# A change to a kernel

A Trainium2 kernel in raw Bass. Each change is traced through the code before it is run; then its result is given, and at the end why.

## The inputs

From the reference program:

~~~python
kernel_name = 'mk_adj_ffn_d2_adj_r2_b71f40'
~~~

The reference program's inputs, by name, type and shape:

~~~text
x: float32 [32, 256, 128]
adj: float32 [32, 256, 256]
L0_gnn_w_se: float32 [3, 128]
L0_gnn_b_se: float32 [3]
L0_gnn_conv1_w: float32 [128, 128, 1]
L0_gnn_bn1_g: float32 [128]
L0_gnn_bn1_b: float32 [128]
L0_gnn_bn1_m: float32 [128]
L0_gnn_bn1_v: float32 [128]
L0_gnn_conv2_w: float32 [128, 128, 17]
L0_gnn_bn2_g: float32 [128]
L0_gnn_bn2_b: float32 [128]
L0_gnn_bn2_m: float32 [128]
L0_gnn_bn2_v: float32 [128]
L0_gnn_w_msg: float32 [128, 128]
L0_gnn_b_msg: float32 [128]
L0_gnn_w_ih: float32 [384, 256]
L0_gnn_b_ih: float32 [384]
L0_gnn_w_hh: float32 [384, 128]
L0_gnn_b_hh: float32 [384]
L0_ffn_W_in: float32 [128, 644]
L0_ffn_conv_w: float32 [384, 4]
L0_ffn_conv_b: float32 [384]
L0_ffn_dt_bias: float32 [4]
L0_ffn_A_log: float32 [4]
L0_ffn_D: float32 [4]
L0_ffn_norm_w: float32 [256]
L0_ffn_W_out: float32 [256, 128]
L0_ffn_W_lin: float32 [128, 128]
L0_ffn_b_lin: float32 [128]
L1_gnn_weight: float32 [128, 128]
L1_gnn_bias: float32 [128]
L1_ffn_router_w: float32 [8, 128]
L1_ffn_w1: float32 [8, 341, 128]
L1_ffn_w2: float32 [8, 128, 341]
L1_ffn_w3: float32 [8, 341, 128]
~~~

## The kernel

This version passes the check below. Parts that the changes do not touch are left out, as marked.

~~~python
from contextlib import ExitStack
import concourse.bass as bass
from concourse import mybir
F32 = mybir.dt.float32
F32R = mybir.dt.float32r
ACT = mybir.ActivationFunctionType
ALU = mybir.AluOpType
AX = mybir.AxisListType
P = 128
BS = 32
N = 256
T = 4
G = 2
S = T * P
STEPS = BS * N // S
NT = STEPS * T
EPS = 1e-5
class Step:
    def __init__(self, u, p, steps=STEPS, mod=2):
        self.u, self.p, self.t, self.steps, self.mod = u, p, mod * u + p, steps, mod
    def back(self, lag):
        q = self.p - lag
        return Step(self.u + q // self.mod, q % self.mod, self.steps, self.mod)
    def live(self):
        return not isinstance(self.t, int) or 0 <= self.t < self.steps
def run_steps(eng, body, lags, steps=STEPS, mod=2):
    head = lags // mod + 1
    for t in range(mod * head):
        body(Step(t // mod, t % mod, steps, mod))
    with eng.Fori(head, steps // mod) as u:
        for p in range(mod):
            body(Step(u, p, steps, mod))
    for t in range(steps, steps + lags):
        body(Step(t // mod, t % mod, steps, mod))
def need(eng, sem, count):
    if isinstance(count, int) and count <= 0:
        return
    eng.wait_ge(sem, count)
def hold(eng, sem, count):
    need(eng, sem, count)
    if not isinstance(count, int):
        eng.nop(nofuse=True)
class Pair:
    def __init__(self, hi, lo):
        self.hi, self.lo = hi, lo
    def __getitem__(self, k):
        return Pair(self.hi[k], self.lo[k])
def product(pe, out, lhsT, rhs, start, stop):
    pe.matmul(out, lhsT.hi, rhs.hi, start=start, stop=False)
    pe.matmul(out, lhsT.hi, rhs.lo, start=False, stop=False)
    return pe.matmul(out, lhsT.lo, rhs.hi, start=False, stop=stop)
class Phase:
    def __init__(self, nc, ctx, name):
        self.nc, self.ctx, self.name, self.sems = nc, ctx, name, []
        ctx.callback(self.clear)
    def clear(self):
        self.nc.clear_and_free_semaphores(self.sems)
        self.nc.all_engine_barrier()
    def sb(self, name, shape, dt=F32):
        return self.ctx.enter_context(self.nc.sbuf_tensor(self.name + name, shape, dt))
    def pair(self, name, shape):
        return Pair(self.sb(name + "_hi", shape, F32R), self.sb(name + "_lo", shape, F32R))
    def psum(self, name, shape):
        return self.ctx.enter_context(self.nc.psum_tensor(self.name + name, shape, F32))
    def sem(self, name):
        self.sems.append(self.nc.alloc_semaphore(name=self.name + name))
        return self.sems[-1]
def column(v):
    return v.rearrange("(p a) -> p a", a=1)
def spread(v, parts=P):
    return bass.AP(v.tensor, v.offset, [[0, parts]] + list(v.ap))
def layer_norm_stats(dve, X, s, stats, mv, stats_done, mv_done):
    for j in range(T):
        dve.bn_stats(stats[:, s.p, j, :], X[:, s.t * T + j, :]).then_inc(stats_done, 1)
    for j in range(T):
        hold(dve, stats_done, T * s.t + j + 1)
        dve.bn_aggr(mv[:, s.p, j, :], stats[:, s.p, j, :]).then_inc(mv_done, 1)
def layer_norm_rstd(pool, s, mv, veps, minus_half, rstd, mv_done, veps_done, rstd_done, xn_ready):
    need(pool, xn_ready, T * (s.t - 1))
    hold(pool, mv_done, T * (s.t + 1))
    pool.tensor_scalar(veps[:, s.p], mv[:, s.p, :, 1], EPS, None, ALU.add).then_inc(veps_done, 1)
    need(pool, veps_done, s.t + 1)
    pool.tensor_tensor(rstd[:, s.p], veps[:, s.p], minus_half[:], ALU.pow).then_inc(rstd_done, 1)
def layer_norm_apply(dve, X, s, xn, mv, rstd, rstd_done, xn_ready):
    need(dve, rstd_done, s.t + 1)
    for j in range(T):
        dve.tensor_scalar(xn[:, j, :], X[:, s.t * T + j, :], mv[:, s.p, j, 0:1], rstd[:, s.p, j:j + 1], ALU.subtract, ALU.mult).then_inc(xn_ready, 1)
def gnn_phase(nc, x_dram, adjT_dram, adj_dram, w, X, norm, eye):
    TAPS = 17
    EVEN, ODD = (TAPS + 1) // 2, TAPS // 2
    PAD = TAPS // 2
    M = N // 2
    MS = M + EVEN - 1
    MP = MS + 2
    INNER = slice(PAD // 2, PAD // 2 + M)
    ME = M + 2
    L0, R0, KD = 0, 32, 27
    with ExitStack() as ctx:
        ph = Phase(nc, ctx, "g_")
        sb, pair, sem = ph.sb, ph.pair, ph.sem
# ... lines 101 to 111 left out
        BN = {"g1": 0, "b1": 1, "m1": 2, "v1": 3, "g2": 4, "b2": 5, "m2": 6, "v2": 7}
        B_IH, B_HH = 8, 11
# ... lines 114 to 142 left out
        E = sb("E", [P, G, 2, N])
        Am = sb("Am", [P, G, 2, N])
        A = pair("A", [P, G, 2, N])
# ... lines 146 to 171 left out
        w_hi, w_split_first, w_split_rest = sem("w_hi"), sem("w_split_first"), sem("w_split_rest")
        consts, eye_in = sem("consts"), sem("eye_in")
        bn_ready = sem("bn_ready")
        x_in = [sem(f"x_in{p}") for p in range(2)]
# ... lines 176 to 189 left out
        nmp_done, nmp_hi, nmp_split = sem("nmp_done"), sem("nmp_hi"), sem("nmp_split")
        ghn_done, gh_ready, r_done, z_done, n_done = (sem(s) for s in ("ghn_done", "gh_ready", "r_done", "z_done", "n_done"))
        tr_ready, tz_ready, rg_ready, u_ready, tn_ready, d_ready, g_ready, hT_ready = (
            sem(s) for s in ("tr_ready", "tz_ready", "rg_ready", "u_ready", "tn_ready", "d_ready", "g_ready", "hT_ready"))
# ... lines 194 to 201 left out
        def _(sp):
            def body(s):
                if s.live():
                    hold(sp, mv_done, T * (s.t - 1))
                    sp.dma_start(X[:, bass.ts(s.t, T), :], x_dram[bass.ts(s.t, T)].rearrange("t p d -> p t d")).then_inc(x_in[s.p], 16)
                    if isinstance(s.t, int) and s.t == 0:
                        sp.dma_start(vecs[:], w["gnn_vecs"]).then_inc(vecs_in, 16)
                        sp.dma_start(lr_cols[:], w["lr_const"]).then_inc(consts, 16)
                        sp.dma_start(eye[:], w["eye"]).then_inc(eye_in, 16)
                    hold(sp, masked, s.t - 1)
# ... lines 212 to 218 left out
        def _(pool):
# ... lines 220 to 242 left out
            def body(s):
# ... lines 244 to 247 left out
                if isinstance(s.t, int) and s.t == 0:
                    pool.wait_ge(w_in[CONV2], 16)
                    taps = stages[CONV2][:].rearrange("p (k d) -> p k d", k=TAPS)
                    sums = tap_sums[:].rearrange("p (k d) -> p k d", k=EVEN)
                    pool.tensor_tensor(sums[:, 0:ODD], taps[:, 0:2 * ODD:2], taps[:, 1:2 * ODD:2], ALU.add).then_inc(sums_ready, 1)
                    pool.tensor_copy(sums[:, ODD], taps[:, 2 * ODD]).then_inc(sums_ready, 1)
                if a.live():
                    need(pool, t1_ready, a.t + 1)
# ... lines 256 to 272 left out
        def _(act):
# ... lines 274 to 276 left out
            def high_part(k):
                act.wait_ge(w_in[k], 16)
                act.activation(weights[k][0].hi[:], stages[k][:], ACT.Copy).then_inc(w_hi, 1)
            for k in range(FIRST):
                high_part(k)
            act.wait_ge(consts, 16)
            def body(s):
                b = s.back(1)
# ... lines 285 to 343 left out
                if b.live():
                    act.wait_ge(r_done, b.t + 1)
                    need(act, rg_ready, b.t)
                    act.activation(tr[:], p_r[:], ACT.Tanh, bias=scales[:, 4:5], scale=0.5).then_inc(tr_ready, 1)
                    act.wait_ge(z_done, b.t + 1)
                    need(act, g_ready, b.t)
                    act.activation(tz[:], p_z[:], ACT.Tanh, bias=scales[:, 5:6], scale=0.5).then_inc(tz_ready, 1)
# ... lines 351 to 363 left out
        def _(dve):
            def body(s):
# ... lines 366 to 425 left out
                if a.live():
                    dve.wait_ge(msg_done, a.t + 1)
                    need(dve, msg_hi_f, 2 * a.t)
                    if first:
                        dve.wait_ge(loaded, 16)
                        dve.wait_ge(consts, 16)
                        dve.wait_ge(bn_ready, 11)
                    bb = b_msg[:].rearrange("p (a d) -> p a d", a=1).broadcast_to([P, T, P])
# ... lines 434 to 485 left out
        def _(pe):
            pe.wait_ge(eye_in, 16)
            def body(s):
                b, c = s.back(1), s.back(2)
                first = isinstance(b.t, int) and b.t == 0
                def distances(q):
                    pe.wait_ge(right_ready, q.t + 1)
                    need(pe, x_updated, q.t - 1)
                    need(pe, v_ready, 2 * q.t)
                    for g in range(G):
                        for a in range(2):
                            m0 = g * N + a * P
                            last = pe.matmul(p_dist[:, g, a, :], left[L0:L0 + KD, m0:m0 + P], right[:, g * N:(g + 1) * N], start=True, stop=True)
                    last.then_inc(dist_done, 1)
                if first:
# ... lines 501 to 538 left out
                if b.live():
# ... lines 540 to 543 left out
                    xb = xs[:, b.p]
                    product(pe, p_n[:], w_hh[:, 2 * P:3 * P], xb, True, True).then_inc(ghn_done, 1)
                    product(pe, p_r[:], w_hh[:, 0:P], xb, True, False)
                    product(pe, p_z[:], w_hh[:, P:2 * P], xb, True, False)
                if s.live():
                    pe.wait_ge(x_split, s.t + 1)
# ... lines 550 to 553 left out
                    need(pe, nmp_split, s.t)
                    product(pe, p_lr[0:64, :], w_lr[:, :], xb, True, True).then_inc(lr_done, 1)
                    product(pe, p_conv1[:], conv1[:, :], xb, True, True).then_inc(conv1_done, 1)
                    need(pe, v_ready, 2 * s.t)
                    for j in range(T):
                        last = product(pe, p_msg[:, j * P:(j + 1) * P], xb[:, j * P:(j + 1) * P], w_msg[:, :], True, True)
                    last.then_inc(msg_done, 1)
                if b.live():
                    pe.wait_ge(xc_split, b.t + 1)
                    pe.wait_ge(nmp_split, b.t + 1)
                    for k, (bank, done) in enumerate(((p_r, r_done), (p_z, z_done), (p_n, n_done))):
                        if bank is p_n:
                            pe.wait_ge(gh_ready, b.t + 1)
                        product(pe, bank[:], w_ih[:, k * P:(k + 1) * P], xc[:, :], bank is p_n, False)
                        product(pe, bank[:], w_ih[:, (3 + k) * P:(4 + k) * P], nm[:, :], False, True).then_inc(done, 1)
                if s.live() and not (isinstance(s.t, int) and s.t == 0):
                    distances(s)
            run_steps(pe, body, 2)
HEADS = 4
HD = 64
DI = HEADS * HD
DS = 64
XBC = DI + 2 * DS
TAPS = 4
DT, NEG_CUM = 0, 1
def mamba_weights(nc, ctx, w):
    shapes = {
        "w_in": ([P, DI + XBC], w["W_in_zx"]),
        "w_outT": ([P, DI], w["W_outT"]),
        "w_lin": ([P, P], w["W_lin"]),
        "vecs": ([P, 3 * TAPS + 3 + 2], w["mamba_vecs"]),
        "D": ([P, 2], w["D"]),
        "never": ([P, P], w["never"]),
        "b_lin": ([P, P], spread(w["b_lin"])),
    }
    return {name: (ctx.enter_context(nc.sbuf_tensor("m_" + name, shape, F32)), src) for name, (shape, src) in shapes.items()}
def mamba_phase(nc, w, next_weights, X, XT, table, norm, inv, cum_dram, eye):
    SILU, DEC, W_LAG, Y_LAG, GATED, OUT, UPDATE = 1, 1, 2, 2, 3, 4, 5
    NB = 3 * P
    SEQ_ROWS = P - HEADS
    DECS = G * HEADS + 1
    with ExitStack() as ctx:
        ph = Phase(nc, ctx, "m_")
        sb, sem = ph.sb, ph.sem
        w_in, w_outT, w_lin, vecs, D, never, b_lin = (next_weights[name][0] for name in ("w_in", "w_outT", "w_lin", "vecs", "D", "never", "b_lin"))
        w_dt = sb("w_dt", [P, SEQ_ROWS + P])
        per_row = sb("per_row", [P, 2])
        A_pos = sb("A_pos", [P, 1])
        ones_row = sb("ones_row", [P, N])
        dt_, dA, cum_ = (sb(s, [P, N]) for s in ("dt", "dA", "cum_rows"))
        w_out = sb("w_out", [P, 2, P])
        minus_half, ones, eps = sb("minus_half", [P, T]), sb("ones", [P, 1]), sb("eps", [P, 1])
        cum = sb("cum", [P, 2, HEADS, S])
        late = sb("late", [P, 2, HEADS, G, P])
        c_ = sb("c", [P, 2, 3, G, N])
        xs = sb("xs", [P, 3, 2, S])
        zs = sb("zs", [P, 3, 2, S])
        Bt, Ct = sb("Bt", [DS, 2, S]), sb("Ct", [DS, 2, S])
        xdt = sb("xdt", [P, 2, T, DI])
        dec = sb("dec", [P, G, HEADS, NB])
        W = sb("W", [P, 2, G, HEADS, NB])
        skip = sb("skip", [P, 2, P])
        y2 = sb("y2", [P, 2, 2, S])
        sq = sb("sq", [P, 2, S])
        sqs = sb("sqs", [P, S])
        ms, rs = sb("ms", [P, 2, T]), sb("rs", [P, 2, T])
        stats = sb("stats", [P, T, 6])
        xn = y2[:].rearrange("p a k s -> p (a k s)")[:, 0:3 * S].rearrange("p (b t d) -> p b t d", b=3, t=T)
        logs, rough, vr, vrr = (sqs[:, k * P:(k + 1) * P].rearrange("p (k t) -> p k t", k=2) for k in range(4))
        absu, e_, l_, u_ = (sq[:, k // 2, k % 2 * N:(k % 2 + 1) * N] for k in range(4))
        p_x = ph.psum("p_x", [P, 3, S])
        p_zY = ph.psum("p_zY", [P, 2, S])
        p_hG = ph.psum("p_hG", [P, 2, S])
        p_o = ph.psum("p_o", [P, S])
        p_xh = p_hG[:].rearrange("p a b -> p (a b)").rearrange("p (t d) -> p t d", t=T)
        p_ss = p_zY[:, 0, 0:T]
        p_xT = [p_hG[:, 0], p_hG[:, 1], p_zY[:, 0]]
        p_w2 = p_zY[:, 1, 0:2 * P].rearrange("p (k d) -> p k d", k=2)
        p_dt = p_o[:, 0:N]
        p_turned = [bank.rearrange("p (c d) -> p c d", c=2) for bank in (p_hG[:, 0, 0:N], p_o[:, N:2 * N])]
        names = ("cleared rows_in next_loaded eps_ready ones_ready logs_done rough_done chain inv_ready xn_ready xT_done XT_ready dt_done A_ready "
                 "abs_ready e_ready l_ready u_ready dt_ready dA_ready cum_ready turned_done table_ready written "
                 "consts w2_done w2_ready x_done first_tap taps z_done zs_ready xs_ready B_ready C_ready xh_done xdt_ready G_done "
                 "masked first_late late_biased late_ready dec_ready W_ready Y_done y2_ready sq_ready sqs_ready ss_done ms_ready rs_ready out_done biased x_updated skip_ready stats_done mv_done")
        q = {s: sem(s) for s in names.split()}
        cum_in = [sem(f"cum_in{p}") for p in range(2)]
        block = ctx.enter_context(nc.Block())
        END = STEPS + UPDATE
        triangle = never[:].rearrange("p (a b l) -> p a b l", a=1, b=1).broadcast_to([P, HEADS, G, P])
        def live(s):
            return 0 <= s < STEPS
        def late_bias(s):
            return table[:, s * T + 1:s * T + T:2, NEG_CUM].rearrange("p g (h a) -> p h g a", a=1).broadcast_to([P, HEADS, G, P])
        @block.sync
        def _(sp):
            sp.dma_start(per_row[:], w["dt_rows"]).then_inc(q["rows_in"], 16)
            sp.wait_ge(q["cleared"], 1)
            sp.dma_start(w_dt[:, SEQ_ROWS:P], w["W_dt"]).then_inc(q["rows_in"], 16)
            for dst, src in next_weights.values():
                sp.dma_start(dst[:], src).then_inc(q["next_loaded"], 16)
            sp.wait_ge(q["cum_ready"], 1)
            sp.dma_start(cum_dram.rearrange("h (j l) -> j h l", l=N), cum_[:]).then_inc(q["written"], 16)
            sp.wait_ge(q["next_loaded"], 16 * len(next_weights))
            sp.wait_ge(q["written"], 16)
            for s in range(STEPS):
                need(sp, q["dec_ready"], DECS * (s - 1))
                sp.dma_start(cum[:, s % 2], cum_dram[:, s * S:(s + 1) * S].partition_broadcast(P)).then_inc(cum_in[s % 2], 16)
        @block.gpsimd
        def _(pool):
            pool.memset(eps[:], EPS).then_inc(q["eps_ready"], 1)
            pool.memset(w_dt[:], 0.0).then_inc(q["cleared"], 1)
            pool.memset(ones_row[:], 1.0).then_inc(q["ones_ready"], 1)
            pool.memset(minus_half[:], -0.5).then_inc(q["consts"], 1)
            pool.memset(ones[:], 1.0).then_inc(q["consts"], 1)
            pool.wait_ge(q["consts"], 2)
            pool.wait_ge(q["next_loaded"], 16 * len(next_weights))
            pool.wait_ge(q["xn_ready"], NT)
            bb = b_lin[:].rearrange("p (a d) -> p a d", a=1).broadcast_to([P, 2, P])
            for i in range(END):
                s, o = i, i - OUT
                if live(o):
                    pool.wait_ge(q["sq_ready"], o + 1)
                    need(pool, q["ss_done"], o)
                    pool.tensor_tensor(sqs[:], sq[:, 0], sq[:, 1], ALU.add).then_inc(q["sqs_ready"], 1)
                if live(s):
                    pool.wait_ge(cum_in[s % 2], 16 * (s // 2 + 1))
                    rows = cum[:, s % 2].rearrange("p h (g b l) -> p h g b l", g=G, b=2)
                    pool.tensor_tensor(rows[:, :, :, 0], rows[:, :, :, 0], triangle, ALU.add).then_inc(q["masked"], 1)
                    if s:
                        pool.wait_ge(q["table_ready"], 4)
                        pool.tensor_tensor(late[:, s % 2], rows[:, :, :, 1], late_bias(s), ALU.add).then_inc(q["late_biased"], 1)
                        pool.wait_ge(q["late_biased"], s)
                        pool.tensor_tensor(late[:, s % 2], late[:, s % 2], triangle, ALU.add).then_inc(q["late_ready"], 1)
                    for half in range(2):
                        xt = X[:, s * T + 2 * half:s * T + 2 * half + 2, :]
                        pool.tensor_tensor(xt, xt, bb, ALU.add).then_inc(q["biased"], 1)
                if live(o):
                    need(pool, q["x_updated"], T * (o - 1))
                    pool.wait_ge(q["ms_ready"], o + 1)
                    pool.tensor_tensor(rs[:, o % 2], ms[:, o % 2], minus_half[:], ALU.pow).then_inc(q["rs_ready"], 1)
        @block.scalar
        def _(act):
            act.preload_act_table_set("natural_log_exp_and_others")
            act.wait_ge(q["eps_ready"], 1)
            act.activation(logs[:], norm[:, 0:3:2], ACT.Ln, bias=eps[:, 0:1]).then_inc(q["logs_done"], 1)
            act.wait_ge(q["logs_done"], 1)
            act.activation(rough[:], logs[:], ACT.Exp, scale=-0.5).then_inc(q["rough_done"], 1)
            act.wait_ge(q["rows_in"], 16 * 2)
            act.activation(A_pos[:], per_row[:, 1:2], ACT.Exp).then_inc(q["A_ready"], 1)
            def first_taps(s):
                for k in range(3):
                    act.wait_ge(q["x_done"], 3 * s + k + 1)
                    last_tap = k * TAPS + TAPS - 1
                    act.activation(c_[:, s % 2, k], p_x[:, k].rearrange("p (g n) -> p g n", g=G), ACT.Identity, scale=vecs[:, last_tap:last_tap + 1],
                                   bias=vecs[:, 3 * TAPS + k:3 * TAPS + k + 1]).then_inc(q["first_tap"], 1)
            for s in range(STEPS):
                act.wait_ge(q["xT_done"], s + 1)
                act.activation(XT[:, s * S:(s + 1) * S], p_xT[s % 3], ACT.Copy).then_inc(q["XT_ready"], 1)
            act.wait_ge(q["dt_done"], 1)
            act.activation(absu[:], p_dt, ACT.Abs, bias=per_row[:, 0:1]).then_inc(q["abs_ready"], 1)
            act.wait_ge(q["abs_ready"], 1)
            act.activation(e_[:], absu[:], ACT.Exp, scale=-1.0).then_inc(q["e_ready"], 1)
            act.wait_ge(q["e_ready"], 1)
            act.activation(l_[:], e_[:], ACT.Ln, bias=1.0).then_inc(q["l_ready"], 1)
            act.wait_ge(q["next_loaded"], 16 * len(next_weights))
            first_taps(0)
            act.wait_ge(q["w2_done"], 1)
            for k in range(2):
                act.activation(w_out[:, k, :], p_w2[:, k], ACT.Copy, scale=vecs[:, 15 + k:16 + k]).then_inc(q["w2_ready"], 1)
            pieces = table[:].rearrange("p (j c) k h -> p k c j h", c=2)
            act.wait_ge(q["turned_done"], 1)
            for c in range(2):
                act.activation(pieces[:, DT, c], p_turned[DT][:, c].rearrange("p (j h) -> p j h", h=HEADS), ACT.Copy).then_inc(q["table_ready"], 1)
            act.preload_act_table(ACT.Silu)
            for i in range(END):
                s, d, y, o = i, i - DEC, i - GATED, i - OUT
                if live(d):
                    cc = c_[:, d % 2].rearrange("p k g n -> p k (g n)")
                    act.wait_ge(q["taps"], 9 * (d + 1))
                    need(act, q["Y_done"], d - 2)
                    need(act, q["xh_done"], d - 2)
                    act.activation(xs[:, d % 3], cc[:, 0:2], ACT.Silu).then_inc(q["xs_ready"], 1)
                    need(act, q["G_done"], d - 1)
                    act.activation(Bt[:, d % 2], cc[0:DS, 2], ACT.Silu).then_inc(q["B_ready"], 1)
                    act.activation(Ct[:, d % 2], cc[DS:P, 2], ACT.Silu).then_inc(q["C_ready"], 1)
                if live(s):
                    need(act, q["C_ready"], s - 1)
                    if s:
                        first_taps(s)
                    act.wait_ge(q["z_done"], s + 1)
                    need(act, q["y2_ready"], s - 2)
                    act.activation(zs[:, s % 3], p_zY[:], ACT.Silu).then_inc(q["zs_ready"], 1)
                if live(o):
                    act.wait_ge(q["ss_done"], o + 1)
                    need(act, q["rs_ready"], o - 1)
                    act.activation(ms[:, o % 2], p_ss, ACT.Identity, scale=1.0 / DI, bias=eps[:, 0:1]).then_inc(q["ms_ready"], 1)
                if d == 0:
                    act.wait_ge(q["turned_done"], 2)
                    for c in range(2):
                        act.activation(pieces[:, NEG_CUM, c], p_turned[NEG_CUM][:, c].rearrange("p (j h) -> p j h", h=HEADS), ACT.Copy, scale=-1.0).then_inc(q["table_ready"], 1)
                if live(d):
                    act.wait_ge(q["table_ready"], 4)
                    act.wait_ge(q["masked"], d + 1)
                    need(act, q["W_ready"], 2 * d)
                    for g in range(G):
                        for h in range(HEADS):
                            act.activation(dec[:, g, h, 0:N], cum[:, d % 2, h, g * N:(g + 1) * N], ACT.Exp,
                                           bias=table[:, d * T + 2 * g, NEG_CUM, h:h + 1]).then_inc(q["dec_ready"], 1)
                    act.wait_ge(q["first_late"], 2)
                    need(act, q["late_ready"], d)
                    act.activation(dec[:, :, :, N:NB], late[:, d % 2].rearrange("p h g l -> p g h l"), ACT.Exp).then_inc(q["dec_ready"], 1)
                if live(y):
                    need(act, q["sqs_ready"], y)
                    act.wait_ge(q["y2_ready"], y + 1)
                    act.activation(sq[:], y2[:, y % 2], ACT.Square).then_inc(q["sq_ready"], 1)
        @block.vector
        def _(dve):
            dve.wait_ge(q["eps_ready"], 1)
            dve.wait_ge(q["rough_done"], 1)
            dve.scalar_tensor_tensor(out=vr[:], in0=norm[:, 0:3:2], scalar=EPS, in1=rough[:], op0=ALU.add, op1=ALU.mult).then_inc(q["chain"], 1)
            dve.wait_ge(q["chain"], 1)
            dve.scalar_tensor_tensor(out=vrr[:], in0=vr[:], scalar=-0.5, in1=rough[:], op0=ALU.mult, op1=ALU.mult).then_inc(q["chain"], 1)
            dve.wait_ge(q["chain"], 2)
            dve.scalar_tensor_tensor(out=inv[:], in0=vrr[:], scalar=1.5, in1=rough[:], op0=ALU.add, op1=ALU.mult).then_inc(q["inv_ready"], 1)
            dve.wait_ge(q["inv_ready"], 1)
            for s in range(STEPS):
                need(dve, q["xT_done"], s - 2)
                for j in range(T):
                    t = s * T + j
                    dve.tensor_scalar(xn[:, s % 3, j, :], X[:, t, :], norm[:, 1, t:t + 1], inv[:, 1, t:t + 1], ALU.subtract, ALU.mult).then_inc(q["xn_ready"], 1)
            def later_taps(s):
                for tap in range(TAPS - 1):
                    shift = TAPS - 1 - tap
                    for k in range(3):
                        if tap == 0:
                            dve.wait_ge(q["first_tap"], 3 * s + k + 1)
                        else:
                            dve.wait_ge(q["taps"], 9 * s + 3 * (tap - 1) + k + 1)
                        out = c_[:, s % 2, k, :, shift:]
                        x = p_x[:, k].rearrange("p (g n) -> p g n", g=G)[:, :, 0:N - shift]
                        dve.scalar_tensor_tensor(out=out, in0=x, scalar=vecs[:, k * TAPS + tap:k * TAPS + tap + 1], in1=out, op0=ALU.mult, op1=ALU.add).then_inc(q["taps"], 1)
            dve.wait_ge(q["next_loaded"], 16 * len(next_weights))
            for k in range(2):
# ... lines 797 to 809 left out
            for i in range(END):
                s, d, v, y, u = i, i - DEC, i - W_LAG, i - GATED, i - UPDATE
                if live(y):
                    dve.wait_ge(q["Y_done"], y + 1)
                    dve.wait_ge(q["zs_ready"], y + 1)
                    need(dve, q["out_done"], y - 1)
                    need(dve, q["sq_ready"], y - 1)
                    dve.tensor_tensor(y2[:, y % 2], p_zY[:], zs[:, y % 3], ALU.mult).then_inc(q["y2_ready"], 1)
                if live(v):
                    dve.wait_ge(q["dec_ready"], DECS * (v + 1))
                    dve.wait_ge(q["G_done"], v + 1)
                    need(dve, q["Y_done"], v - 1)
                    for g in range(G):
                        gm = p_hG[:, g, 0:NB].rearrange("p (a n) -> p a n", a=1).broadcast_to([P, HEADS, NB])
                        dve.tensor_tensor(W[:, v % 2, g], dec[:, g], gm, ALU.mult).then_inc(q["W_ready"], 1)
                if live(u):
                    dve.wait_ge(q["rs_ready"], u + 1)
                    dve.wait_ge(q["biased"], 2 * (u + 1))
                    dve.wait_ge(q["out_done"], u + 1)
                    for j in range(T):
# ... lines 830 to 840 left out
                if live(d):
                    dve.wait_ge(q["table_ready"], 2)
                    dve.wait_ge(q["xh_done"], d + 1)
                    need(dve, q["Y_done"], d - 1)
                    dt = table[:, d * T:(d + 1) * T, DT].rearrange("p t (h a) -> p t h a", a=1).broadcast_to([P, T, HEADS, HD])
                    dve.tensor_tensor(xdt[:, d % 2].rearrange("p t (h e) -> p t h e", h=HEADS), p_xh.rearrange("p t (h e) -> p t h e", h=HEADS), dt, ALU.mult).then_inc(q["xdt_ready"], 1)
                if d == 0:
                    dve.wait_ge(cum_in[0], 16)
# ... lines 849 to 854 left out
        def _(pe):
            def x_product(s):
                xT = XT[:, s * S:(s + 1) * S]
                for k in range(3):
                    pe.matmul(p_x[:, k], w_in[:, DI + k * P:DI + (k + 1) * P], xT, start=True, stop=True).then_inc(q["x_done"], 1)
            for i in range(STEPS + 1):
                s, b = i, i - 1
# ... lines 862 to 877 left out
            for k in range(2):
                last = pe.matmul(p_w2[:, k], w_outT[:, k * P:(k + 1) * P], w_lin[:], start=True, stop=True)
            last.then_inc(q["w2_done"], 1)
            pe.wait_ge(q["w2_ready"], 2)
            pe.wait_ge(q["XT_ready"], STEPS)
            for k in range(2):
                last = pe.matmul(p_zY[:, k], w_in[:, k * P:(k + 1) * P], XT[:, 0:S], start=True, stop=True)
            last.then_inc(q["z_done"], 1)
            def turn(src, k):
                for c in range(2):
                    last = pe.transpose(p_turned[k][:, c], src[:, c * P:(c + 1) * P], eye[:])
                last.then_inc(q["turned_done"], 1)
            pe.wait_ge(q["dt_ready"], 1)
            turn(dt_, DT)
            pe.wait_ge(q["consts"], 2)
            for i in range(END):
                s, d, v, o = i, i - DEC, i - Y_LAG, i - OUT
                if live(s) and s:
                    xT = XT[:, s * S:(s + 1) * S]
                    need(pe, q["taps"], 9 * s)
                    need(pe, q["first_tap"], 3 * s)
                    x_product(s)
                    if s == 1:
                        pe.wait_ge(q["cum_ready"], 1)
                        turn(cum_, NEG_CUM)
                    need(pe, q["zs_ready"], s)
                    need(pe, q["y2_ready"], s - 2)
                    for k in range(2):
                        last = pe.matmul(p_zY[:, k], w_in[:, k * P:(k + 1) * P], xT, start=True, stop=True)
                    last.then_inc(q["z_done"], 1)
                if live(o):
                    need(pe, q["x_updated"], T * o)
                    pe.wait_ge(q["y2_ready"], o + 1)
                    for j in range(T):
                        for k in range(2):
                            last = pe.matmul(p_o[:, j * P:(j + 1) * P], y2[:, o % 2, k, j * P:(j + 1) * P], w_out[:, k, :], start=k == 0, stop=k == 1)
                    last.then_inc(q["out_done"], 1)
                    pe.wait_ge(q["zs_ready"], min(s + 1, STEPS))
                    need(pe, q["y2_ready"], min(s - 2, STEPS))
                    pe.wait_ge(q["sqs_ready"], o + 1)
                    for j in range(T):
                        last = pe.matmul(p_ss[:, j:j + 1], sqs[:, j * P:(j + 1) * P], ones[:], start=True, stop=True)
                    last.then_inc(q["ss_done"], 1)
                if live(d):
                    if d == 0:
                        pe.wait_ge(q["table_ready"], 2)
                    need(pe, q["W_ready"], 2 * d)
                    pe.wait_ge(q["xs_ready"], d + 1)
                    for j in range(T):
                        for k in range(2):
                            last = pe.transpose(p_xh[:, j, k * P:(k + 1) * P], xs[:, d % 3, k, j * P:(j + 1) * P], eye[:])
                    last.then_inc(q["xh_done"], 1)
                if live(v):
                    pe.wait_ge(q["zs_ready"], min(s + 1, STEPS))
                    need(pe, q["y2_ready"], v)
                    if live(o):
                        pe.wait_ge(q["ms_ready"], o + 1)
                    pe.wait_ge(q["W_ready"], 2 * (v + 1))
                    pe.wait_ge(q["xdt_ready"], v + 1)
                    pe.wait_ge(q["xs_ready"], v + 1)
                    pe.wait_ge(q["skip_ready"], 2)
                    for g in range(G):
                        for h in range(HEADS):
                            k, p0 = h // 2, h % 2 * HD
                            hs = slice(h * HD, (h + 1) * HD)
                            l0 = g * N
                            pe.matmul(p_zY[p0:p0 + HD, k, l0:l0 + N], skip[:, k, p0:p0 + HD], xs[:, v % 3, k, l0:l0 + N], start=True, stop=False)
                            pe.matmul(p_zY[p0:p0 + HD, k, l0:l0 + N], xdt[:, v % 2, 2 * g, hs], W[:, v % 2, g, h, 0:N], start=False, stop=False)
                            last = pe.matmul(p_zY[p0:p0 + HD, k, l0 + P:l0 + N], xdt[:, v % 2, 2 * g + 1, hs], W[:, v % 2, g, h, N:NB], start=False, stop=True)
                    last.then_inc(q["Y_done"], 1)
                if live(d):
                    pe.wait_ge(q["xdt_ready"], d + 1)
                    pe.wait_ge(q["B_ready"], d + 1)
                    pe.wait_ge(q["C_ready"], d + 1)
                    for g in range(G):
                        l0 = g * N
                        pe.matmul(p_hG[:, g, 0:N], Bt[:, d % 2, l0:l0 + P], Ct[:, d % 2, l0:l0 + N], start=True, stop=True)
                        last = pe.matmul(p_hG[:, g, N:NB], Bt[:, d % 2, l0 + P:l0 + N], Ct[:, d % 2, l0 + P:l0 + N], start=True, stop=True)
                    last.then_inc(q["G_done"], 1)
BF16 = mybir.dt.bfloat16
I32 = mybir.dt.int32
EX = 8
TOPK = 2
H = 341
HP = H + 1
CH = [(0, P), (P, P), (2 * P, H - 2 * P)]
PASS = NT + EX
RUN = PASS - 1
SLOTS = TOPK * RUN
REGION = PASS * P
QUAD = 4
SPARE = PASS - NT
ROWS = EX * REGION + SPARE * P
NOWHERE = 1 << 20
RES, XN, ROW = 0, P + 4, 2 * P + 4
HOME, GATE = (P, P + 2), (P + 1, P + 3)
def expert_weights(nc, ctx):
    def pair(name, shape):
        return Pair(*(ctx.enter_context(nc.sbuf_tensor(f"{name}_{part}", shape, F32R)) for part in ("hi", "lo")))
    w2 = ctx.enter_context(nc.sbuf_tensor("w2", [P, len(CH), EX, P], F32))
    return pair("w1", [P, EX, HP]), pair("w3", [P, EX, HP]), w2
def dispatch_phase(nc, w, X, norm, dinv, rows, source, words, filled, pad_at, nothing, experts, adjT_dram, sorted_dram, eye):
    ADJ = 5
    XS, AGG, OUT = 0, 1, 2
    NORM2 = OUT + 1
    TURN2, COPY2, LOG, TAKE = OUT + 2, OUT + 3, OUT + 3, OUT + 4
    GROUP = 2
    TG = GROUP * T
    PICK, DEST = TAKE, TAKE + 1
    KE = TOPK * EX
    END = STEPS + DEST + 1
    w1, w3, w2 = experts
    with ExitStack() as ctx:
        ph = Phase(nc, ctx, "c_")
        sb, sem = ph.sb, ph.sem
        weight, bias = sb("weight", [P, P]), sb("bias", [P, P])
        router, rev = sb("router", [P, EX]), sb("rev", [P, EX])
        before, ones = sb("before", [P, P]), sb("ones", [P, P])
        slot_no = sb("slot_no", [P, PASS])
        bases = sb("bases", [P, KE])
        restart = sb("restart", [P, KE, TG + 1])
        token_i = sb("token_i", [P, NT], I32)
        dest = sb("dest", [P, TOPK, NT], I32)
# ... lines 1001 to 1028 left out
        names = ("w_in bias_in picks_in early cleared bases_in carried logs1_done rough1_done norm1_ready stats2_done mv2_done logs_done rough_done "
                 "scale_ready shift_ready xs_ready agg_done aggT_ready out_done biased updated "
                 "xn2_ready xT2_done xT2_ready log_done log_ready chain gaps_ready ex_ready ranked dest_ready gates_ready "
                 "w_hi w_split scattered nothing_ready counted padded tokens_in")
        q = {s: sem(s) for s in names.split()}
        adjT_in = [sem(f"adjT_in{p}") for p in range(ADJ)]
        w_loaded = [sem(f"w_loaded{k}") for k in range(3)]
        block = ctx.enter_context(nc.Block(no_gpsimd_drain=True))
        weights = [(w["w1T"], w1), (w["w3T"], w3)]
        raw = [wk.lo[:, :, 0:H].bitcast(F32) for _, wk in weights]
        W_STEP = (STEPS, STEPS + 2)
        def live(s):
            return 0 <= s < STEPS
        def group(s):
            n, half = divmod(s, GROUP)
            return (n, half) if live(s) else (None, None)
        def pad_run(eng, experts_):
            for e in experts_:
                at = eng.value_load(pad_at[0:1, e:e + 1], min_val=0, max_val=EX * REGION - P)
                eng.dma_start(sorted_dram[0][bass.ds(at, P)], nothing[:]).then_inc(q["padded"], 16)
        @block.sync
        def _(sp):
            def load(i):
                sp.dma_start(adjT[:, i % ADJ], adjT_dram[i * G:(i + 1) * G].rearrange("g (a m) n -> m g a n", m=P)).then_inc(adjT_in[i % ADJ], 16)
# ... lines 1053 to 1078 left out
        def _(pool):
# ... lines 1080 to 1090 left out
            for i in range(END + 1):
                for s in range(2 * i, min(2 * i + 2, STEPS)):
                    pool.wait_ge(q["xs_ready"], T * (i + 1))
                    tt = slice(s * T, (s + 1) * T)
                    pool.tensor_tensor(rows[:, tt, RES:RES + P], X[:, tt, :], bb, ALU.add).then_inc(q["biased"], 1)
                if i == 2:
                    for part_ in (w1.hi, w1.lo, w3.hi, w3.lo):
# ... lines 1098 to 1112 left out
        def _(act):
# ... lines 1114 to 1118 left out
            for i in range(END):
# ... lines 1120 to 1136 left out
                if live(s):
                    need(act, q["agg_done"], s - 1)
                    act.wait_ge(q["norm1_ready"], 2)
                    for j in range(T):
                        t = s * T + j
                        act.activation(xs[:, s % 2, j], X[:, t], ACT.Identity, bias=shift1[:, t:t + 1], scale=scale1[:, t:t + 1]).then_inc(q["xs_ready"], 1)
                if i in W_STEP:
                    n = W_STEP.index(i)
# ... lines 1145 to 1166 left out
        def _(dve):
            count_ = [0]
            def then(ins):
                count_[0] += 1
                ins.then_inc(q["chain"], 1)
                dve.wait_ge(q["chain"], count_[0])
            def wide(v):
                return v.rearrange("p (t a) -> p t a", a=1).broadcast_to(full)
# ... lines 1175 to 1182 left out
            for i in range(END):
                u, c = i - OUT, i - NORM2
                if live(c):
                    dve.wait_ge(q["rough_done"], c + 1)
# ... lines 1187 to 1192 left out
                if live(u):
                    dve.wait_ge(q["biased"], u + 1)
                    dve.wait_ge(q["out_done"], u + 1)
                    for j in range(T):
# ... lines 1197 to 1258 left out
            def per_expert(v):
                return v.rearrange("p (a e) -> p a e", a=1).broadcast_to(by_slot)
# ... lines 1261 to 1277 left out
        def _(pe):
            pe.wait_ge(q["early"], 1)
            for i in range(END):
                o, a, e, f = i - OUT, i - AGG, i - TURN2, i - LOG
                if live(o):
                    if o == 0:
# ... lines 1284 to 1286 left out
                    for j in range(T):
                        last = pe.matmul(p_out[o % 2][:, j * P:(j + 1) * P], aggT[:, o % 2, j * P:(j + 1) * P], weight[:], start=True, stop=True)
                    last.then_inc(q["out_done"], 1)
                if live(a):
                    need(pe, q["aggT_ready"], a - 1)
                    pe.wait_ge(adjT_in[a % ADJ], 16 * (a // ADJ + 1))
                    pe.wait_ge(q["xs_ready"], T * (a + 1))
                    for g in range(G):
                        for h in range(2):
# ... lines 1296 to 1304 left out
                if n is not None and half == GROUP - 1:
                    need(pe, q["dest_ready"], 2 * n)
                    pe.wait_ge(q["carried"], n + 1)
                    pe.matmul(p_rank[:].rearrange("p a b -> p (a b)"), ones[:], upto[:, n % 2].rearrange("p a b -> p (a b)"), start=True, stop=False)
                    pe.matmul(p_rank[:, :, 0:TG], before[:], hot[:, n % 2, :, 1:TG + 1], start=False, stop=True).then_inc(q["ranked"], 1)
                if live(f):
                    need(pe, q["log_ready"], f)
                    pe.wait_ge(q["xT2_ready"], f + 1)
                    for j in range(T):
                        last = pe.matmul(p_log[:, j, :], xT2[:, f % 2, j * P:(j + 1) * P], router[:], start=True, stop=True)
                    last.then_inc(q["log_done"], 1)
def expert_phase(nc, source, words, filled, pad_at, nothing, experts, sorted_dram, out_dram, eye):
    XG, D3 = 12, 3
    TURN, TURN_G, DOWN = 2, 2, 4
    DRAIN = TURN + DOWN
    TICKS = SLOTS + (TOPK - 1) * DRAIN
    with ExitStack() as ctx:
        ph = Phase(nc, ctx, "e_")
        sb, pair, sem = ph.sb, ph.pair, ph.sem
# ... lines 1324 to 1334 left out
        x_in, scattered = ([sem(f"{n}{p}") for p in range(XG)] for n in ("x_in", "scattered"))
        block = ctx.enter_context(nc.Block(no_gpsimd_drain=True))
        def live(t):
            return 0 <= t < TICKS and t % (RUN + DRAIN) < RUN
        def upto(t):
            return sum(live(v) for v in range(t + 1))
        def turns(t):
            return sum(live(v + TURN) or live(v - TURN_G) for v in range(-TURN, t + 1))
        def slot(t):
            o = upto(t) - 1
            return o // RUN, o % RUN, o % XG, o // XG
        def sends(p, slots):
            return len(range(p, slots, XG))
# ... lines 1348 to 1370 left out
        def _(pool):
            for t in filter(live, range(TICKS)):
                k, _u, b, _n = slot(t)
                pool.wait_ge(q["y_ready"], upto(t))
                home = bass.IndirectOffsetOnAxis(ap=xg[:, b, HOME[k]:HOME[k] + 1].bitcast(I32), axis=0)
                if k:
                    sent = pool.indirect_dma_start(out_dram, home, xg[:, b, RES:RES + P], None, bounds_check=NT * P - 1, oob_is_err=False)
                else:
                    sent = pool.indirect_dma_start(sorted_dram[1], home, xg[:, b], None, bounds_check=ROWS - 1, oob_is_err=False)
                sent.then_inc(scattered[b], 16)
            for p in range(XG):
                pool.wait_ge(scattered[p], 16 * sends(p, SLOTS))
        @block.scalar
        def _(act):
            act.preload_act_table(ACT.Silu)
            act.wait_ge(q["p_g_clear"], 2)
            for i in range(-TURN, TICKS + TURN_G):
                a, c = i + TURN, i - TURN_G
                if live(i):
                    need(act, q["g_ready"], upto(i - 2))
                    act.wait_ge(q["h1_done"], upto(i))
                    act.activation(sl[:, i % 2], p_h1[i % 2][:, 0:HP], ACT.Silu).then_inc(q["sl_ready"], 1)
                if live(c):
                    need(act, q["y_done"], upto(c - D3))
# ... lines 1395 to 1423 left out
        def _(pe):
            pe.wait_ge(q["p_g_clear"], 2)
            up_word, down_word = pe.alloc_register("up_word"), pe.alloc_register("down_word")
            def expert_of(word, t):
                k, u, _b, _n = slot(t)
                if u % QUAD == 0:
                    pe.reg_load(word, words[0:1, k, u // QUAD:u // QUAD + 1])
                return pe.snap((pe.snap(word) // EX ** (u % QUAD)) % EX, min_val=0, max_val=EX - 1)
            for i in range(-TURN, TICKS + DOWN):
                a, c, d = i + TURN, i - TURN_G, i - DOWN
                if live(i):
# ... lines 1435 to 1437 left out
                    for bank, wk, done in ((p_h1, w1, "h1_done"), (p_h3, w3, "h3_done")):
                        rhs = Pair(wk.hi[:].rearrange("p e h -> p (e h)"), wk.lo[:].rearrange("p e h -> p (e h)"))[:, bass.ts(e, HP)]
                        product(pe, bank[i % 2][:, 0:HP], xT[:, i % D3], rhs, True, True).then_inc(q[done], 1)
                if live(a) or live(c):
                    need(pe, q["x_split"], upto(a - 2))
# ... lines 1443 to 1461 left out
def build(nc, ins, out_dram, scratch):
    with ExitStack() as ctx:
        X = ctx.enter_context(nc.sbuf_tensor("x_tokens", [P, NT, P], F32))
        eye = ctx.enter_context(nc.sbuf_tensor("eye", [P, P], F32))
        norm = ctx.enter_context(nc.sbuf_tensor("norm", [P, 3, NT], F32))
        inv = ctx.enter_context(nc.sbuf_tensor("inv", [P, 2, NT], F32))
        x_dram = ins["x"].rearrange("b (t p) d -> (b t) p d", p=P)
        gnn_phase(nc, x_dram, ins["adjT"], ins["adj"], ins, X, norm, eye)
        with ExitStack() as table_ctx:
            XT = table_ctx.enter_context(nc.sbuf_tensor("xT_all", [P, NT * P], F32))
            table = table_ctx.enter_context(nc.sbuf_tensor("table", [P, NT, 2, HEADS], F32))
            weights = mamba_weights(nc, table_ctx, ins)
            mamba_phase(nc, ins, weights, X, XT, table, norm, inv, scratch["cum"], eye)
        pad_at = ctx.enter_context(nc.sbuf_tensor("pad_at", [P, TOPK * EX], I32))
        nothing = ctx.enter_context(nc.sbuf_tensor("nothing", [P, ROW], F32))
        source = ctx.enter_context(nc.sbuf_tensor("source", [P, TOPK, PASS], I32))
        words = ctx.enter_context(nc.sbuf_tensor("words", [P, TOPK, PASS // QUAD], I32))
        filled = ctx.enter_context(nc.sbuf_tensor("filled", [P, 1], I32))
        rows = ctx.enter_context(nc.sbuf_tensor("rows", [P, NT, ROW], F32))
# ... lines 1481 to 1484 left out
def kernel(x, adj, L0_gnn_w_se, L0_gnn_b_se, L0_gnn_conv1_w, L0_gnn_bn1_g, L0_gnn_bn1_b, L0_gnn_bn1_m, L0_gnn_bn1_v,
# ... lines 1486 to 1492 left out
    def lay(a, *order):
        a = np.asarray(a)
        return np.ascontiguousarray(a.transpose(*order) if order else a)
# ... lines 1496 to 1504 left out
    arrays = {
# ... lines 1506 to 1519 left out
        "bases": np.tile(np.arange(EX, dtype=np.float32) * REGION, TOPK),
        "restart": np.tile(np.array([0.0] + [1.0] * 8, np.float32), TOPK * EX),
        "gcn_w": lay(L1_gnn_weight), "gcn_b": lay(L1_gnn_bias),
        "W_in_zx": lay(np.asarray(L0_ffn_W_in)[:, :DI + XBC]), "W_dt": lay(np.asarray(L0_ffn_W_in)[:, DI + XBC:]),
        "dt_rows": np.tile(np.stack([np.asarray(L0_ffn_dt_bias), np.asarray(L0_ffn_A_log)], axis=1), (BS, 1)), "D": lay(np.repeat(np.asarray(L0_ffn_D), HD).reshape(2, P), 1, 0), "b_lin": lay(L0_ffn_b_lin),
# ... lines 1525 to 1530 left out
    ins = {name: nc.dram_tensor(f"in_{name}", a.shape, F32, kind="ExternalInput").ap() for name, a in arrays.items()}
    out = nc.dram_tensor("out", (BS, N, P), F32, kind="ExternalOutput").ap()
    scratch = {"cum": nc.dram_tensor("cum_scratch", (HEADS, BS * N), F32, kind="Internal").ap(),
               "sorted0": nc.dram_tensor("sorted0_scratch", (ROWS, ROW), F32, kind="Internal").ap(),
               "sorted1": nc.dram_tensor("sorted1_scratch", (ROWS, ROW), F32, kind="Internal").ap()}
# ... lines 1536 to 1539 left out
~~~

## The check

Each version is built for the chip and then run in the instruction-level simulator with its race detector on. The run must end, and the outputs must be finite and agree with the reference within bounds. A version can fail by a data race, a semaphore race, a deadlock, NaN or inf, wrong values, a read of memory that it has not written, or a refusal by the build. The simulator fills memory that was never written with NaN and refuses most reads of bytes that still belong to an earlier tile. The race detector takes semaphore waits and drains, with what follows from them, as order. Queue order serves between TensorE's matmuls and transposes, except in the row-tile case below; on another engine it does not order a compute instruction's write after an earlier compute instruction's read, whatever the distance. It also counts as data races, when nothing orders them, two engines on one PSUM bank and 32-partition quadrant, reads included; two matmuls from different row tiles of one tiling mode into one bank and quadrant; and two Pool instructions in which different Q7 cores both read or both write the same 16 partitions, the cores being counted from each operand's start partition. A wait on an engine's compute instruction covers its earlier compute instructions. Most reads of SBUF or PSUM bytes last written under another tensor's name are refused, padding included.

## Change 1, to the kernel above

~~~diff
--- before.py
+++ after.py
@@ -608,7 +608,7 @@
         c_ = sb("c", [P, 2, 3, G, N])
         xs = sb("xs", [P, 3, 2, S])
         zs = sb("zs", [P, 3, 2, S])
-        Bt, Ct = sb("Bt", [DS, 2, S]), sb("Ct", [DS, 2, S])
+        BC, CB = sb("BC", [P, 2, G, N]), sb("CB", [P, 2, N])
         xdt = sb("xdt", [P, 2, T, DI])
         dec = sb("dec", [P, G, HEADS, NB])
         W = sb("W", [P, 2, G, HEADS, NB])
@@ -633,7 +633,7 @@
         p_turned = [bank.rearrange("p (c d) -> p c d", c=2) for bank in (p_hG[:, 0, 0:N], p_o[:, N:2 * N])]
         names = ("cleared rows_in next_loaded eps_ready ones_ready logs_done rough_done chain inv_ready xn_ready xT_done XT_ready dt_done A_ready "
                  "abs_ready e_ready l_ready u_ready dt_ready dA_ready cum_ready turned_done table_ready written "
-                 "consts w2_done w2_ready x_done first_tap taps z_done zs_ready xs_ready B_ready C_ready xh_done xdt_ready G_done "
+                 "consts w2_done w2_ready x_done first_tap taps z_done zs_ready xs_ready BC_ready CB_ready xh_done xdt_ready G_done "
                  "masked first_late late_biased late_ready dec_ready W_ready Y_done y2_ready sq_ready sqs_ready ss_done ms_ready rs_ready out_done biased x_updated skip_ready stats_done mv_done")
         q = {s: sem(s) for s in names.split()}
         cum_in = [sem(f"cum_in{p}") for p in range(2)]
@@ -670,11 +670,20 @@
             pool.wait_ge(q["xn_ready"], NT)
             bb = b_lin[:].rearrange("p (a d) -> p a d", a=1).broadcast_to([P, 2, P])
             for i in range(END):
-                s, o = i, i - OUT
+                s, d, o = i, i - DEC, i - OUT
                 if live(o):
                     pool.wait_ge(q["sq_ready"], o + 1)
                     need(pool, q["ss_done"], o)
                     pool.tensor_tensor(sqs[:], sq[:, 0], sq[:, 1], ALU.add).then_inc(q["sqs_ready"], 1)
+                if live(d):
+                    pool.wait_ge(q["BC_ready"], d + 1)
+                    need(pool, q["G_done"], d - 1)
+                    pool.wait_ge(q["biased"], 2 * (d + 1))
+                    need(pool, q["sqs_ready"], d + 2 - OUT)
+                    pool.tensor_copy(CB[0:DS, d % 2], BC[DS:P, d % 2, 0]).then_inc(q["CB_ready"], 1)
+                    pool.wait_ge(q["CB_ready"], 2 * d + 1)
+                    pool.tensor_copy(CB[DS:P, d % 2], BC[0:DS, d % 2, 1]).then_inc(q["CB_ready"], 1)
+                    pool.wait_ge(q["CB_ready"], 2 * (d + 1))
                 if live(s):
                     pool.wait_ge(cum_in[s % 2], 16 * (s // 2 + 1))
                     rows = cum[:, s % 2].rearrange("p h (g b l) -> p h g b l", g=G, b=2)
@@ -734,10 +743,9 @@
                     need(act, q["xh_done"], d - 2)
                     act.activation(xs[:, d % 3], cc[:, 0:2], ACT.Silu).then_inc(q["xs_ready"], 1)
                     need(act, q["G_done"], d - 1)
-                    act.activation(Bt[:, d % 2], cc[0:DS, 2], ACT.Silu).then_inc(q["B_ready"], 1)
-                    act.activation(Ct[:, d % 2], cc[DS:P, 2], ACT.Silu).then_inc(q["C_ready"], 1)
+                    act.activation(BC[:, d % 2], c_[:, d % 2, 2], ACT.Silu).then_inc(q["BC_ready"], 1)
                 if live(s):
-                    need(act, q["C_ready"], s - 1)
+                    need(act, q["BC_ready"], s - 1)
                     if s:
                         first_taps(s)
                     act.wait_ge(q["z_done"], s + 1)
@@ -947,12 +955,14 @@
                     last.then_inc(q["Y_done"], 1)
                 if live(d):
                     pe.wait_ge(q["xdt_ready"], d + 1)
-                    pe.wait_ge(q["B_ready"], d + 1)
-                    pe.wait_ge(q["C_ready"], d + 1)
+                    pe.wait_ge(q["BC_ready"], d + 1)
+                    pe.wait_ge(q["CB_ready"], 2 * (d + 1))
+                    B = (BC[0:DS, d % 2, 0], CB[DS:P, d % 2])
+                    C = (CB[0:DS, d % 2], BC[DS:P, d % 2, 1])
                     for g in range(G):
-                        l0 = g * N
-                        pe.matmul(p_hG[:, g, 0:N], Bt[:, d % 2, l0:l0 + P], Ct[:, d % 2, l0:l0 + N], start=True, stop=True)
-                        last = pe.matmul(p_hG[:, g, N:NB], Bt[:, d % 2, l0 + P:l0 + N], Ct[:, d % 2, l0 + P:l0 + N], start=True, stop=True)
+                        pe.matmul(p_hG[:, g, 0:N], B[g][:, 0:P], C[g], start=True, stop=True)
+                    for g in range(G):
+                        last = pe.matmul(p_hG[:, g, N:NB], B[g][:, P:N], C[g][:, P:N], start=True, stop=True)
                     last.then_inc(q["G_done"], 1)
 BF16 = mybir.dt.bfloat16
 I32 = mybir.dt.int32
~~~

### Trace

1. The hunks in order.
   - Allocation: `Bt`, `Ct` ([64, 2, 512] each) become `BC` [128, 2, 2, 256] and `CB` [128, 2, 256].
   - Names: `B_ready C_ready` become `BC_ready CB_ready`.
   - Pool loop: adds `d`, four waits, a copy into `CB[0:DS]`, a wait, a copy into `CB[DS:P]` and a closing wait.
   - ScalarE: two Silu activations become one over 128 partitions, and `need(act, q["C_ready"], s - 1)` becomes `BC_ready`.
   - TensorE: the waits become `BC_ready >= d + 1` and `CB_ready >= 2 * (d + 1)`, operands come from `B` and `C` tuples, and the four G matmuls are reordered, in banks `p_hG[:, 0]` and `p_hG[:, 1]` as before.

2. Space and semaphores. Before, 2 x 4096 = 8192 bytes per partition; now 4096 + 2048 = 6144. The semaphore count is unchanged. Some lines of this phase are left out (797-809, 830-840, 849-854, 862-877); nothing is assumed about them.

3. Contents. Is each operand the right half? `c_[:, d % 2, 2]` holds B in partitions 0-63 and C in 64-127, as the removed lines read them. `BC[:, d % 2]` and its source are both [128, 2, 256].
   - g = 0: B is `BC[0:DS, slot, 0]`. C is `CB[0:DS, slot]`, copied from `BC[DS:P, slot, 0]`, which is C of graph 0.
   - g = 1: B is `CB[DS:P, slot]`, copied from `BC[0:DS, slot, 1]`, which is B of graph 1. C is `BC[DS:P, slot, 1]`.
   
   Shapes are [64, 128] against [64, 256] into 256 columns, then [64, 128] against [64, 128] into columns 256 to 383. These are the old products.

4. Operand legality. Both matmul operands of g = 0 start at partition 0 and both of g = 1 at partition 64, so each pair shares one row position, with K = 64. The Trainium skill's TensorE page allows row starts 0/32/64/96 matching the operands' start partitions. The Pool copies are SBUF to SBUF with one input each; 64 partitions starting at 64 or 0 fit on both sides.

5. PSUM across row tiles. Do two row tiles meet in a bank? `p_hG` is [128, 2, 512] fp32, so each `g` has its own 2 KiB bank. Row tile 0 writes only bank 0 of the pair and row tile 64 only bank 1, at every step. The other printed writers of these banks are 128-row transposes. Between `p_xh` transposes and G stands `xdt_ready >= d + 1`, itself behind `xh_done`; between G and the next transposes stands `W_ready >= 2 * d`, behind `G_done`. Within a bank, the second `start=True` clears bits, not data, and the first product is already complete in its own group. No conflict.

6. Does `G_done`, on the last g = 1 matmul, cover g = 0's `N:NB` matmul in another row tile? The skill's tiling section says matmuls complete in program order and that one increment on the last tile's matmul is sound. The check also lets a wait cover earlier instructions. The vector engine's W reads are therefore ordered.

7. Reuse of `BC`. ScalarE writes slot d % 2 after `G_done >= d - 1`, meaning G of d - 2 is done. Pool also read that slot at d - 2. TensorE started that G only after `CB_ready >= 2 * (d - 1)`, so both copies of d - 2 were complete. For d = 2: `G_done >= 1`, reached after `CB_ready >= 2`. For d = 15: `G_done >= 14`, after `CB_ready >= 28`. Ordered transitively.

8. Reuse of `CB`. Pool writes after `need(pool, q["G_done"], d - 1)`; the reader of d - 2 is finished. First read: TensorE waits `CB_ready >= 2 * (d + 1)`, i.e. 2 at d = 0 and 32 at d = 15. The first copy of a step gives 2d + 1, insufficient on its own, as needed. Only Pool increments this semaphore.

9. Pool core ownership. The first copy reads 64-127 with cores counted from 64, where a full-width instruction has cores 4-7 there. Every Pool neighbour must be ordered by a wait. OUT is 4, so o = i - 4 = d - 3.
   - d = 0 (i = 1): the last earlier Pool instruction is the second bias add of i = 0; `biased >= 2` covers it.
   - d = 2 (i = 3): o = -1, so there is no `sqs`; `biased >= 6` covers iteration 2.
   - d = 3 (i = 4): `sqs` of o = 0 is the last one; `sqs_ready >= d + 2 - OUT` = 1 covers it.
   - d = 4 (i = 5): `rs` of o = 0 ran at the end of i = 4, unmentioned by `biased`; `sqs` of o = 1 follows it, and `sqs_ready >= 2` covers both.
   - d = 15 (i = 16): `sqs_ready >= 13` is o = 12, the last issued.
   
   Between the copies stands `CB_ready >= 2 * d + 1`; after them `CB_ready >= 2 * (d + 1)` precedes `masked`, or at i = 16 precedes `rs`. No neighbour is left open.

10. `c_` reuse. `first_taps(s)` overwrites slot s % 2 after `BC_ready >= s - 1`, so the Silu of s - 2 has finished reading. At s = 2 this is 1. The `xs` activation precedes it on ScalarE and is covered by the same wait.

11. Deadlock. Pool now waits on `BC_ready` before `masked` of the same iteration. At iteration i, `BC_ready >= i` comes at the top of ScalarE's iteration i. That needs ScalarE's iteration i - 1 finished, `taps >= 9 * i` and `G_done >= i - 2`.
   - ScalarE's i - 1 needs `masked` and `late_ready` from Pool's i - 2, and `sqs_ready >= i - 4`, from Pool's i - 1.
   - It also needs `ss_done` from TensorE's i - 1, whose `sqs_ready` is produced in Pool's i - 1.
   - `taps` of step i - 1 need first taps of ScalarE's i - 1. The lines placing the call are partly left out; ScalarE needed the same count before the change.
   - TensorE's G at iteration i needs the Pool copies of iteration i, which need G only of two steps earlier.

12. The start and tail of that chain. At i = 1, Pool needs `BC_ready >= 1`; ScalarE reaches it before `table_ready` 3 and 4, which Pool wants only later for `late_bias(1)`. `biased >= 2` comes from Pool's i = 0. At i = 16 Pool copies for d = 15 with s no longer live; `sqs` of o = 12 needs `sq_ready >= 13`, from ScalarE's i = 15. `ms_ready` for `rs` at iteration i comes from ScalarE after its BC, with `ss_done` fed by `sqs` issued before the copies. No cycle closes.

13. Weighing. Operands, slots, banks and counts agree. The riskiest new access is the partition-shifted Pool copy beside full-width Pool work, closed by `need(pool, q["sqs_ready"], d + 2 - OUT)` together with the `biased` and `CB_ready` waits. Next is the row-tile-64 matmul, closed by separate banks per `g`. The remaining doubt lies in detector treatment of row tiles. The forecast is a pass.

Verdict before the run: it passes the check (chance of passing: 87 in 100).

### Result

The version passed the check. It also gave the right result on a Trainium2 chip.

## Why change 1 passed

A near version failed with a data race:

~~~text
RaceCondition: Serialization hazard (Pool instruction with Q7 core 4 reading SBUF partitions 64-79 then Pool instruction with Q7 core 0 reading SBUF partitions 64-79): the earlier instruction is Pool instruction #139 and engine Pool is only synchronized with Pool instructions through #136 when the current instruction issues; two Q7 cores both reading, or both writing, the same 16 SBUF partitions at the same time can corrupt data and hang the Pool engine (seen on trn2 hardware). Make the Pool engine wait for the earlier instruction's completion before it issues the current one.
Earlier instruction:
[cut]
~~~

From that version to this one:

~~~diff
--- before.py
+++ after.py
@@ -679,6 +679,10 @@
                     pool.wait_ge(q["BC_ready"], d + 1)
                     need(pool, q["G_done"], d - 1)
+                    pool.wait_ge(q["biased"], 2 * (d + 1))
+                    need(pool, q["sqs_ready"], d + 2 - OUT)
                     pool.tensor_copy(CB[0:DS, d % 2], BC[DS:P, d % 2, 0]).then_inc(q["CB_ready"], 1)
+                    pool.wait_ge(q["CB_ready"], 2 * d + 1)
                     pool.tensor_copy(CB[DS:P, d % 2], BC[0:DS, d % 2, 1]).then_inc(q["CB_ready"], 1)
+                    pool.wait_ge(q["CB_ready"], 2 * (d + 1))
                 if live(s):
                     pool.wait_ge(cum_in[s % 2], 16 * (s // 2 + 1))
~~~

The place most easily broken is Pool's shifted copy, `pool.tensor_copy(CB[0:DS, d % 2], BC[DS:P, d % 2, 0])`. The check's rule counts Q7 cores from each operand's start partition; the message repeats only that two cores must not both read, or both write, the same 16 partitions. So core 0 reads partitions 64-79 here, while a full-width Pool instruction reads them with core 4.

The near version lacks the four waits. Its message names exactly that order: core 4 reading 64-79, then core 0, with #139 not covered and Pool synchronized only through #136. Three uncovered instructions fit the mask add and two bias adds of i = 0 before the copy at i = 1; the message text is cut, so this pair is likely, not named.

In the passing version `pool.wait_ge(q["biased"], 2 * (d + 1))` gives 2 at d = 0 and closes it. From d = 3, `need(pool, q["sqs_ready"], d + 2 - OUT)` covers the newest `sqs` add (1 at d = 3, 13 at d = 15) and, from d = 4, the `rs` power before it. The closing `CB_ready` wait protects the next full-width instruction. A near version lacking only one of these waits is not run. This version also gave the right result on the chip.

The trace in hindsight. Step 9 decided it: it named the core count from 64 and matched `biased` and `sqs_ready` to the newest Pool instruction at d = 0, 2, 3, 4 and 15. All those values recount correctly.

One sentence there is too broad: "Every Pool neighbour must be ordered by a wait". The two copies use cores 0-3 on both sides, reading 64-127 then 0-63 and writing 0-63 then 64-127. They share no partitions read by two cores or written by two cores, so this rule does not demand the wait between them.

Step 11 rested partly on left-out lines for the `taps` producer, and step 5 covered printed writers only. The result settles both, and the doubt about row tiles in step 13.

To carry over. When a Pool instruction starting at a nonzero partition is added among full-width ones, check that a completion wait covers the newest Pool instruction before it, in each loop range, and that the shifted one is waited on before the next full-width one.
